# A change to a kernel

A Trainium2 kernel in raw Bass. Each change is traced through the code before it is run; then its result is given, and at the end why.

## The inputs

From the reference program:

~~~python
kernel_name = 'mk_cond_resid_d1_seqx_r4_55f2ae'
~~~

The reference program's inputs, by name, type and shape:

~~~text
x: float32 [128, 64, 256]
cond_256: float32 [128, 64]
L0_cond_Wq: float32 [256, 256]
L0_cond_Wk: float32 [256, 256]
L0_cond_Wv: float32 [256, 256]
L0_cond_Wo: float32 [256, 256]
L0_cond_g1w: float32 [256, 64]
L0_cond_g1b: float32 [256]
L0_cond_b1w: float32 [256, 64]
L0_cond_b1b: float32 [256]
L0_cond_g2w: float32 [256, 64]
L0_cond_g2b: float32 [256]
L0_cond_b2w: float32 [256, 64]
L0_cond_b2b: float32 [256]
L0_cond_gate_w: float32 [1024, 256]
L0_cond_hid_w: float32 [1024, 256]
L0_cond_out_w: float32 [256, 1024]
~~~

## The kernel

This version passes the check below. Parts that the changes do not touch are left out, as marked.

~~~python
from contextlib import ExitStack
import concourse.bass as bass
from concourse import mybir
ALU = mybir.AluOpType
ACT = mybir.ActivationFunctionType
AX_X = mybir.AxisListType.X
F32 = mybir.dt.float32
F32R = mybir.dt.float32r
P = 128
B, L, D = 128, 64, 256
DT = 64
HEADS, DH = 16, 16
HID = 4 * D
EPS = 1e-6
SEQS = 8
TOK = SEQS * L
TILES = B // SEQS
BLK = TOK // P
CH = D // P
PAIRS = HEADS // 2
ROWS = 2 * DH
CHUNKS = HID // P
TOGETHER = P // ROWS
ROUNDS = PAIRS // TOGETHER
KEPT = 4
FILL_K, FILL_STEP = 8, 4
GATE, HIDDEN, Y, PAIR = 0, 1, 2, 4
def conditioned_block(nc, x, condT, modT, attW, gateT, hidT, outT, consts, out):
    x_t = x.rearrange("(t k s) l c -> t (s l) k c", k=BLK, s=P // L)
    out_t = out.rearrange("(t k s) l c -> t (s l) k c", k=BLK, s=P // L)
    with ExitStack() as ctx:
        def sb(name, shape, dt=F32):
            return ctx.enter_context(nc.sbuf_tensor(name, shape, dt))
        def sem(name):
            return ctx.enter_context(nc.semaphore(name))
        ps = ctx.enter_context(nc.psum_tensor("ps", [P, 8, 512], F32))
        consts_sb = sb("consts_sb", [P, P + 4 + 4 * CH])
        ident = consts_sb[:, 0:P]
        head_mask = consts_sb[:, P:P + 2]
        own_head = consts_sb[:, P + 2:P + 4]
        mod_bias = consts_sb[:, P + 4:]
        shared = sb("shared", [P, 4, BLK * D])
        raw = shared[:, :, :].rearrange("p (a b) n -> p a (b n)", a=2)
        att_w_hi = sb("att_w_hi", [P, 4, CH, D], F32R)
# ... lines 45 to 62 left out
        xn1 = sb("xn1", [P, CH, TOK])
        xn1_hi = sb("xn1_hi", [P, CH, TOK], F32R)
        xn1_lo = sb("xn1_lo", [P, CH, TOK], F32R)
        queries = sb("queries", [P, CH, SEQS, 2, L])
        keys = sb("keys", [P, CH, TOK])
        values = sb("values", [P, BLK, D])
        row_max = sb("row_max", [P, TOGETHER, SEQS])
        probs = sb("probs", [P, TOGETHER, TOK])
        sums = sb("sums", [P, TOGETHER, SEQS])
        recip = sb("recip", [P, TOGETHER, SEQS])
        probsT = sb("probsT", [P, TOGETHER, TOK])
        attT = sb("attT_sum", [P, TOK])
        attT_hi = sb("attT_hi", [P, 2, TOK], F32R)
        attT_lo = sb("attT_lo", [P, 2, TOK], F32R)
        x_res = sb("x_res", [P, BLK, D])
# ... lines 78 to 93 left out
        mod_mm, mod_done, table_loaded, powers_set = map(sem, ["mod_mm", "mod_done", "table_loaded", "powers_set"])
# ... lines 95 to 98 left out
        q_mm, q_act_done, q_dve_done, k_mm, k_act_done, k_dve_done, v_mm, v_act_done, v_dve_done = map(
            sem, ["q_mm", "q_act_done", "q_dve_done", "k_mm", "k_act_done", "k_dve_done", "v_mm", "v_act_done",
                  "v_dve_done"])
        score_mm, max_done, shift_done, exp_done, summed, recip_done, divided, probsT_mm, probsT_done = map(
            sem, ["score_mm", "max_done", "shift_done", "exp_done", "summed", "recip_done", "divided", "probsT_mm",
                  "probsT_done"])
        pv_mm, attT_first, attT_done = map(sem, ["pv_mm", "attT_first", "attT_done"])
        attT_hi_done, attT_lo_done, proj_mm, x1_done, sum_done = map(
            sem, ["attT_hi_done", "attT_lo_done", "proj_mm", "x1_done", "sum_done"])
        ms2_done, mse2_done, inv2_done, scaled2, scaled2_rest = map(
# ... lines 109 to 114 left out
        def wait(eng, semaphore, count):
            if not isinstance(count, int) or count > 0:
                eng.wait_ge(semaphore, count)
# ... lines 118 to 125 left out
        def alone(t):
            return isinstance(t, int) and t == 0
        def bank_of(t, p):
            return GATE + p % TOGETHER if alone(t) and p >= TOGETHER else PAIR + p % TOGETHER
        def norm1_bank(u, c):
            return PAIR + 2 + c if isinstance(u, int) and u == 1 else GATE + c
        def k_bank(u, c):
            return (GATE, Y)[c] if alone(u) else PAIR + c
        def q_bank(u, c):
            return HIDDEN if alone(u) else GATE + c
        def v_bank(u, half):
            return (GATE, Y)[half] if alone(u) else PAIR + half
        def heads_of(r, head):
            return ps[:, PAIR + 2 * r:PAIR + 2 * r + 2, :].rearrange(
                "p s (k h q) -> p (s k) h q", h=2, q=L)[:, :, head, :]
        block = ctx.enter_context(nc.Block())
        @block.sync
        def _(sp):
            sp.dma_start(x_in[:, :, :], x_t[0]).then_inc(x_loaded, 16)
            sp.dma_start(mod_w, modT).then_inc(mod_in, 16)
            sp.dma_start(raw[:, 0, :], attW).then_inc(att_w_in, 16)
            sp.dma_start(raw[:, 1, :].rearrange("p (c n) -> p c n", c=CH),
                         gateT.rearrange("(c p) n -> p c n", p=P)).then_inc(gate_w_in, 16)
            sp.wait_ge(w_split, 2)
            sp.dma_start(raw[:, 0, :].rearrange("p (c n) -> p c n", c=CH),
                         hidT.rearrange("(c p) n -> p c n", p=P)).then_inc(hid_w_in, 16)
            sp.wait_ge(w_split, 3)
            sp.dma_start(raw[:, 1, :].rearrange("p (j n) -> p j n", j=CHUNKS),
                         outT.rearrange("(j p) n -> p j n", p=P)).then_inc(out_w_in, 16)
            def iteration(t, attend, mlp, finish, ahead):
                if finish and (attend or mlp):
                    sp.wait_ge(result_done, 2 * (t - 1))
                    sp.dma_start(out_t[t - 2], result[:, :, :]).then_inc(stored, 16)
                if finish and not (attend or mlp):
                    for half in range(2):
                        blocks = slice(2 * half, 2 * half + 2)
                        sp.wait_ge(result_done, 2 * (t - 1) - 1 + half)
                        sp.dma_start(out_t[t - 2, :, blocks, :], result[:, blocks, :]).then_inc(stored, 16)
                if ahead:
                    sp.wait_ge(x_res_done, t + 1)
                    sp.wait_ge(scaled1, t + 1)
                    sp.dma_start(x_in[:, :, :], x_t[t + 1]).then_inc(x_loaded, 16)
            over_tiles(sp, iteration)
            sp.wait_ge(stored, 16 * (TILES + 1))
        @block.gpsimd
        def _(pool):
            pool.memset(eps[:, :], EPS).then_inc(powers_set, 1)
            pool.memset(minus_half[:, :], -0.5).then_inc(powers_set, 1)
            pool.wait_ge(powers_set, 2)
            def inverse_rms(u, ms, ms_done, mse, mse_done, inv, inv_done, scaled):
                pool.wait_ge(ms_done, u + 1)
                nc.gpsimd.tensor_tensor(mse[:, :], ms[:, :], eps[:, :], ALU.add).then_inc(mse_done, 1)
                pool.wait_ge(mse_done, u + 1)
                wait(pool, scaled, u)
                nc.gpsimd.tensor_tensor(inv[:, :], mse[:, :], minus_half[:, :], ALU.pow).then_inc(inv_done, 1)
            def low_norm1(u, c):
                pool.wait_ge(xn1_hi_done, CH * u + c + 1)
                wait(pool, v_mm, 2 * u)
                nc.gpsimd.tensor_tensor(xn1_lo[:, c, :], xn1[:, c, :], xn1_hi[:, c, :].bitcast(F32),
                                        ALU.subtract).then_inc(xn1_lo_done, 1)
            def low_norm2(u):
                pool.wait_ge(xn2_hi_done, CH * u + 1)
                wait(pool, hid_mm, CHUNKS * u)
                nc.gpsimd.tensor_tensor(xn2_lo[:, 0, :], xn2[:, 0, :], xn2_hi[:, 0, :].bitcast(F32),
                                        ALU.subtract).then_inc(xn2_lo_first, 1)
            def low_hidden(u, j):
                pool.wait_ge(h_hi_done, CHUNKS * u + j + 1)
                wait(pool, down_mm, CHUNKS * u + j - KEPT + 1)
                nc.gpsimd.tensor_tensor(h_lo[:, j % KEPT, :], h[:, j % 2, :], h_hi[:, j % KEPT, :].bitcast(F32),
                                        ALU.subtract).then_inc(h_lo_done, 1)
            def divide(t, p):
                pool.wait_ge(recip_done, PAIRS * t + p + 1)
                own = probs[:, p % TOGETHER, :].rearrange("p (b k) -> p b k", k=L)
                nc.gpsimd.tensor_tensor(own, own, recip[:, p % TOGETHER, :].unsqueeze(2).to_broadcast([P, SEQS, L]),
                                        ALU.mult).then_inc(divided, 1)
            inverse_rms(0, ms1, ms1_done, mse1, mse1_done, inv1, inv1_done, scaled1)
            def low_weights(n, lo, hi, piece):
                pool.wait_ge(w_hi_done, n + 2)
                nc.gpsimd.tensor_tensor(lo, raw[:, piece, :], hi.bitcast(F32), ALU.subtract).then_inc(w_split, 1)
# ... lines 205 to 213 left out
            def sum_of_inputs(u):
                pool.wait_ge(x1_done, 2 * u + 2)
                wait(pool, result_done, 2 * u)
                nc.gpsimd.tensor_tensor(x_plus_x1[:, :, :], x1[:, :, :], x_res[:, :, :], ALU.add).then_inc(sum_done, 1)
# ... lines 218 to 300 left out
        def _(act):
# ... lines 302 to 306 left out
            def high_weights(n, landed, count, hi, piece):
                act.wait_ge(landed, count)
                nc.scalar.copy(hi, raw[:, piece, :]).then_inc(w_hi_done, 1)
            def mean_squares(u, src, ready, counts, squares, transposed, ms, ms_done):
                wait(act, transposed, CH * u)
                for k in range(BLK):
                    if k % 2 == 0:
                        act.wait_ge(ready, counts[k // 2])
                    last = nc.scalar.activation(squares[:, k, :], src[:, k, :], ACT.Square, scale=float(D) ** -0.5,
                                                accum_out=ms[:, k:k + 1])
                last.then_inc(ms_done, 1)
# ... lines 318 to 326 left out
            def second_norm1(u, bank):
                second_norm(u, 0, ps[:, bank, :], xT1_done, (xn1_lo_done, CH * u), xn1, xn1_second)
            def second_norm2(u):
                second_norm(u, 2, ps[:, PAIR + 3, :], xT2_done, (xn2_lo_second, u), xn2, xn2_second)
            def high_norm1(u, c):
                act.wait_ge((xn1_first, xn1_second)[c], u + 1)
                wait(act, v_mm, 2 * u)
                nc.scalar.copy(xn1_hi[:, c, :], xn1[:, c, :]).then_inc(xn1_hi_done, 1)
            def high_norm2(u, c):
                act.wait_ge((xn2_first, xn2_second)[c], u + 1)
                wait(act, hid_mm, CHUNKS * u)
                nc.scalar.copy(xn2_hi[:, c, :], xn2[:, c, :]).then_inc(xn2_hi_done, 1)
            def first_keys(u):
                act.wait_ge(k_mm, CH * u + 1)
                nc.scalar.copy(keys[:, 0, :], ps[:, k_bank(u, 0), :]).then_inc(k_act_done, 1)
            def first_queries(u):
                act.wait_ge(q_mm, CH * u + 1)
                for head in range(2):
                    last = nc.scalar.activation(queries[:, 0, :, head, :],
                                                ps[:, q_bank(u, 0), :].rearrange("p (b q) -> p b q", q=L), ACT.Copy,
                                                scale=head_mask[:, head:head + 1])
                last.then_inc(q_act_done, 1)
            def first_values(u):
                act.wait_ge(v_mm, 2 * u + 1)
                wait(act, pv_mm, ROUNDS * u)
                nc.scalar.copy(values[:, 0:2, :], ps[:, v_bank(u, 0), :].rearrange("p (k n) -> p k n", k=2)
                               ).then_inc(v_act_done, 1)
            def tanh(u, j):
                act.wait_ge(gate_mm, CHUNKS * u + j + 1)
                wait(act, h_done, CHUNKS * u + j)
                nc.scalar.activation(act_g[:, :], ps[:, GATE, :], ACT.Tanh, scale=0.5).then_inc(tanh_done, 1)
            def high_hidden(u, j):
                act.wait_ge(h_done, CHUNKS * u + j + 1)
                wait(act, down_mm, CHUNKS * u + j - KEPT + 1)
                nc.scalar.copy(h_hi[:, j % KEPT, :], h[:, j % 2, :]).then_inc(h_hi_done, 1)
            def exp(t, p):
                act.wait_ge(shift_done, PAIRS * t + p + 1)
                own = probs[:, p % TOGETHER, :]
                nc.scalar.activation(own, own, ACT.Exp).then_inc(exp_done, 1)
            def keep_transposed(t, p):
                act.wait_ge(probsT_mm, PAIRS * t + p + 1)
                wait(act, pv_mm, ROUNDS * t + p // TOGETHER)
                nc.scalar.copy(probsT[:, p % TOGETHER, :], ps[:, bank_of(t, p), :]).then_inc(probsT_done, 1)
            def first_heads(t, r):
                act.wait_ge(pv_mm, ROUNDS * t + r + 1)
                wait(act, attT_lo_done, ROUNDS * t + r)
                nc.scalar.activation(attT.rearrange("p (b q) -> p b q", q=L),
                                     heads_of(r, 0), ACT.Copy, scale=own_head[:, 0:1]).then_inc(attT_first, 1)
            def high_attention(t, r):
                act.wait_ge(attT_done, ROUNDS * t + r + 1)
                wait(act, proj_mm, 2 * t)
                nc.scalar.copy(attT_hi[:, r, :].rearrange("p (k s q) -> p s k q", s=2, q=L),
                               attT.rearrange("p (s k q) -> p s k q", s=2, q=L)).then_inc(attT_hi_done, 1)
            mean_squares(0, x_in, x_loaded, (16, 16), x_scaled1, xT1_done, ms1, ms1_done)
            act.wait_ge(att_w_in, 16)
            for part in range(2):
# ... lines 383 to 392 left out
            def scale_second(t):
                act.wait_ge(inv2_done, t + 1)
                act.wait_ge(ms2_done, t + 1)
                for k in range(BLK // 2):
                    last = nc.scalar.activation(x_scaled2[:, k, :], x1[:, k, :], ACT.Copy, scale=inv2[:, k:k + 1])
                last.then_inc(scaled2, 1)
            def keep_input(t):
                wait(act, sum_done, t)
                act.wait_ge(x_loaded, 16 * t + 16)
                nc.scalar.copy(x_res[:, :, :], x_in[:, :, :]).then_inc(x_res_done, 1)
            def first_tile(t, attend, mlp, finish, ahead):
# ... lines 404 to 416 left out
                high_weights(3, out_w_in, 16, out_w_hi[:, :, :].rearrange("p j n -> p (j n)"), 1)
                exp(t, 5)
                keep_transposed(t, 4)
                first_heads(t, 0)
                second_norm1(t + 1, norm1_bank(t + 1, 1))
                high_norm1(t + 1, 0)
                exp(t, 6)
                high_norm1(t + 1, 1)
                keep_transposed(t, 5)
                high_attention(t, 0)
                exp(t, 7)
                first_keys(t + 1)
                keep_transposed(t, 6)
                keep_transposed(t, 7)
                first_heads(t, 1)
                high_attention(t, 1)
                first_queries(t + 1)
                mean_squares(t, x1, x1_done, (2 * t + 1, 2 * t + 2), x_scaled2, xT2_done, ms2, ms2_done)
# ... lines 435 to 439 left out
            def last_tile(t, attend, mlp, finish, ahead):
# ... lines 441 to 457 left out
                keep_transposed(t, 3)
                high_hidden(t - 1, 4)
                tanh(t - 1, 5)
                first_heads(t, 0)
                exp(t, 4)
                high_attention(t, 0)
                exp(t, 5)
                tanh(t - 1, 6)
                exp(t, 6)
# ... lines 467 to 470 left out
                keep_transposed(t, 6)
                high_hidden(t - 1, 6)
                keep_transposed(t, 7)
                first_heads(t, 1)
                high_attention(t, 1)
                tanh(t - 1, 7)
                mean_squares(t, x1, x1_done, (2 * t + 1, 2 * t + 2), x_scaled2, xT2_done, ms2, ms2_done)
# ... lines 478 to 482 left out
            def iteration(t, attend, mlp, finish, ahead):
# ... lines 484 to 522 left out
                    tanh(t - 1, 5)
                    high_hidden(t - 1, 4)
                if attend:
                    first_heads(t, 0)
                if ahead:
                    second_norm1(t + 1, GATE + 1)
                    high_norm1(t + 1, 0)
# ... lines 530 to 543 left out
                if ahead:
                    first_keys(t + 1)
                if attend:
                    high_attention(t, 0)
                    keep_transposed(t, 6)
                    keep_transposed(t, 7)
                if ahead:
                    first_queries(t + 1)
                if attend:
                    first_heads(t, 1)
                    high_attention(t, 1)
                if mlp:
                    tanh(t - 1, 7)
# ... lines 557 to 571 left out
        def _(dve):
            def scale_rows(u, src, inv, inv_done, dst, transposed, scaled):
                dve.wait_ge(inv_done, u + 1)
                wait(dve, transposed, CH * u)
                for k in range(BLK):
                    last = nc.vector.tensor_scalar(dst[:, k, :], src[:, k, :], inv[:, k:k + 1], None, ALU.mult)
                last.then_inc(scaled, 1)
            def scale_second_rest(t):
                dve.wait_ge(inv2_done, t + 1)
                for k in range(BLK // 2, BLK):
                    last = nc.vector.tensor_scalar(x_scaled2[:, k, :], x1[:, k, :], inv2[:, k:k + 1], None, ALU.mult)
                last.then_inc(scaled2_rest, 1)
            def of_sequences(m, c, u):
                return mod[:, m, c, bass.ds(u * SEQS, SEQS)].unsqueeze(2).to_broadcast([P, SEQS, L])
# ... lines 586 to 591 left out
            def add_shift(u, m, xn, gained, done):
                dve.wait_ge(gained, u + 1)
                dst = xn[:, 0, :].rearrange("p (b q) -> p b q", q=L)
                nc.vector.tensor_tensor(dst, dst, of_sequences(m, 0, u), ALU.add).then_inc(done, 1)
            def first_norm1(u, bank):
                gain(u, 0, bank, xT1_done, xn1, (xn1_lo_done, CH * u), gained1)
                add_shift(u, 1, xn1, gained1, xn1_first)
            def first_norm2(u):
                gain(u, 2, PAIR + 2, xT2_done, xn2, (xn2_lo_first, u), gained2)
                add_shift(u, 3, xn2, gained2, xn2_first)
            def low_norm2(u):
                dve.wait_ge(xn2_hi_done, CH * u + 2)
                wait(dve, hid_mm, CHUNKS * u)
                nc.vector.tensor_tensor(xn2_lo[:, 1, :], xn2[:, 1, :], xn2_hi[:, 1, :].bitcast(F32),
                                        ALU.subtract).then_inc(xn2_lo_second, 1)
            def second_keys(u):
                dve.wait_ge(k_mm, CH * u + 2)
                nc.vector.tensor_copy(keys[:, 1, :], ps[:, k_bank(u, 1), :]).then_inc(k_dve_done, 1)
            def second_queries(u):
                dve.wait_ge(q_mm, CH * u + 2)
                for head in range(2):
                    last = nc.vector.tensor_scalar(
                        queries[:, 1, :, head, :], ps[:, q_bank(u, 1), :].rearrange("p (b q) -> p b q", q=L),
                        head_mask[:, head:head + 1], None, ALU.mult)
                last.then_inc(q_dve_done, 1)
            def second_values(u):
                dve.wait_ge(v_mm, 2 * u + 2)
                wait(dve, pv_mm, ROUNDS * u)
                nc.vector.tensor_copy(values[:, 2:4, :], ps[:, v_bank(u, 1), :].rearrange("p (k n) -> p k n", k=2)
                                      ).then_inc(v_dve_done, 1)
            def row_maxima(t, p):
                dve.wait_ge(score_mm, ROUNDS * t + p // TOGETHER + 1)
                nc.vector.tensor_reduce(row_max[:, p % TOGETHER, :],
                                        ps[:, bank_of(t, p), :].rearrange("p (b k) -> p b k", k=L),
                                        AX_X, ALU.max).then_inc(max_done, 1)
            def shift(t, p):
                dve.wait_ge(max_done, PAIRS * t + p + 1)
                wait(dve, probsT_mm, PAIRS * t + p - TOGETHER + 1)
                nc.vector.tensor_tensor(probs[:, p % TOGETHER, :].rearrange("p (b k) -> p b k", k=L),
                                        ps[:, bank_of(t, p), :].rearrange("p (b k) -> p b k", k=L),
                                        row_max[:, p % TOGETHER, :].unsqueeze(2).to_broadcast([P, SEQS, L]),
                                        ALU.subtract).then_inc(shift_done, 1)
            def reciprocals(t, p):
                dve.wait_ge(exp_done, PAIRS * t + p + 1)
                nc.vector.tensor_reduce(sums[:, p % TOGETHER, :],
                                        probs[:, p % TOGETHER, :].rearrange("p (b k) -> p b k", k=L),
                                        AX_X, ALU.add).then_inc(summed, 1)
                dve.wait_ge(summed, PAIRS * t + p + 1)
                wait(dve, divided, PAIRS * t + p - TOGETHER + 1)
                nc.vector.reciprocal(recip[:, p % TOGETHER, :], sums[:, p % TOGETHER, :]).then_inc(recip_done, 1)
            def second_heads(t, r):
                dve.wait_ge(attT_first, ROUNDS * t + r + 1)
                dst = attT.rearrange("p (b q) -> p b q", q=L)
                nc.vector.scalar_tensor_tensor(dst, heads_of(r, 1), own_head[:, 1:2], dst,
                                               ALU.mult, ALU.add).then_inc(attT_done, 1)
            def low_attention(t, r):
                dve.wait_ge(attT_hi_done, ROUNDS * t + r + 1)
                wait(dve, proj_mm, 2 * t)
                by_seq = "p (k s q) -> p s k q"
                for seq in range(2):
                    last = nc.vector.tensor_tensor(
                        attT_lo[:, r, :].rearrange(by_seq, s=2, q=L)[:, seq, :, :],
                        attT.rearrange("p (s k q) -> p s k q", s=2, q=L)[:, seq, :, :],
                        attT_hi[:, r, :].rearrange(by_seq, s=2, q=L)[:, seq, :, :].bitcast(F32), ALU.subtract)
                last.then_inc(attT_lo_done, 1)
            def silu(u, j):
                dve.wait_ge(tanh_done, CHUNKS * u + j + 1)
                nc.vector.scalar_tensor_tensor(act_g[:, :], act_g[:, :], 1.0, ps[:, GATE, :],
                                               ALU.add, ALU.mult).then_inc(silu_done, 1)
            def hidden(u, j):
                dve.wait_ge(silu_done, CHUNKS * u + j + 1)
                dve.wait_ge(hid_mm, CHUNKS * u + j + 1)
                wait(dve, h_lo_done, CHUNKS * u + j - 1)
                nc.vector.scalar_tensor_tensor(h[:, j % 2, :], act_g[:, :], 0.5, ps[:, HIDDEN, :],
                                               ALU.mult, ALU.mult).then_inc(h_done, 1)
# ... lines 667 to 692 left out
            def maxima_and_shift(t, p):
                row_maxima(t, p)
                shift(t, p)
            def act_and_gate(u, j):
                silu(u, j)
                hidden(u, j)
            def first_residual(t):
                wait(dve, sum_done, t)
                wait(dve, ms2_done, t)
                if isinstance(t, int) and t == 0:
                    dve.wait_ge(w_split, 5)
                dve.wait_ge(x_res_done, t + 1)
                for half in range(2):
                    dve.wait_ge(proj_mm, 2 * t + half + 1)
                    nc.vector.tensor_tensor(x1[:, 2 * half:2 * half + 2, :],
                                            ps[:, PAIR + 2 + half, :].rearrange("p (k n) -> p k n", k=2),
                                            x_res[:, 2 * half:2 * half + 2, :], ALU.add).then_inc(x1_done, 1)
            def first_tile(t, attend, mlp, finish, ahead):
# ... lines 711 to 734 left out
                row_maxima(t, 7)
                shift(t, 6)
                shift(t, 7)
                second_heads(t, 0)
                reciprocals(t, 6)
                reciprocals(t, 7)
                low_attention(t, 0)
                second_heads(t, 1)
                low_attention(t, 1)
                first_residual(t)
                second_keys(t + 1)
# ... lines 746 to 749 left out
            def last_tile(t, attend, mlp, finish, ahead):
# ... lines 751 to 771 left out
                reciprocals(t, 3)
                silu(t - 1, 4)
                hidden(t - 1, 4)
                second_heads(t, 0)
                silu(t - 1, 5)
                row_maxima(t, 4)
                row_maxima(t, 5)
# ... lines 779 to 786 left out
                shift(t, 7)
                reciprocals(t, 6)
                silu(t - 1, 6)
                low_attention(t, 0)
                hidden(t - 1, 6)
                reciprocals(t, 7)
                second_heads(t, 1)
                low_attention(t, 1)
                first_residual(t)
                silu(t - 1, 7)
# ... lines 797 to 799 left out
            def iteration(t, attend, mlp, finish, ahead):
# ... lines 801 to 843 left out
                    hidden(t - 1, 4)
                    silu(t - 1, 5)
                if attend:
                    second_heads(t, 0)
                if ahead:
                    scale_rows(t + 1, x_in, inv1, inv1_done, x_scaled1, xT1_done, scaled1)
                if mlp:
# ... lines 851 to 870 left out
                if attend:
                    reciprocals(t, 6)
                    reciprocals(t, 7)
                    low_attention(t, 0)
                if ahead:
                    second_queries(t + 1)
                if attend:
                    second_heads(t, 1)
                    low_attention(t, 1)
                if ahead:
                    second_keys(t + 1)
# ... lines 882 to 893 left out
        def _(pe):
            def three_passes(dst, a_hi, a_lo, b_hi, b_lo, first, last, skip=False):
                nc.tensor.matmul(dst, a_hi, b_hi, start=first, stop=False, skip_group_check=skip)
                nc.tensor.matmul(dst, a_hi, b_lo, start=False, stop=False, skip_group_check=skip)
                return nc.tensor.matmul(dst, a_lo, b_hi, start=False, stop=last, skip_group_check=skip)
# ... lines 899 to 914 left out
            def channel_major(m, c, dst):
                w = slice(c * P, (c + 1) * P)
                for i in range(CH):
                    nc.tensor.matmul(dst, att_w_hi[:, m, i, w], xn1_hi[:, i, :], start=i == 0, stop=False)
                    nc.tensor.matmul(dst, att_w_lo[:, m, i, w], xn1_hi[:, i, :], start=False, stop=False)
                for i in range(CH):
                    last = nc.tensor.matmul(dst, att_w_hi[:, m, i, w], xn1_lo[:, i, :], start=False, stop=i == CH - 1)
                return last
            def keep_clock_up(products, bank=Y + 1):
                for n in range(products):
                    nc.tensor.matmul(ps[:, bank, :], att_w_hi[:, 0, 0, 0:P],
                                     att_w_hi[:, 1, :, :].rearrange("p c n -> p (c n)"), start=True, stop=True)
            def project_k(u, c):
                pe.wait_ge(xn1_lo_done, CH * u + CH)
                wait(pe, probsT_done, PAIRS * (u - 1) + TOGETHER + c + 1)
                if isinstance(u, int) and u == 1:
                    pe.wait_ge(attT_done, 1)
                channel_major(1, c, ps[:, k_bank(u, c), :]).then_inc(k_mm, 1)
            def project_q(u, c):
                pe.wait_ge(xn1_lo_done, CH * u + CH)
                if alone(u):
                    wait(pe, q_act_done, c)
                if isinstance(u, int) and u == 1:
                    pe.wait_ge(probsT_done, TOGETHER + c + 1)
                wait(pe, (silu_done, h_done)[c], CHUNKS * (u - 1) - 1)
                channel_major(0, c, ps[:, q_bank(u, c), :]).then_inc(q_mm, 1)
            def project_v(u, half, probs_of=None):
                pe.wait_ge((k_act_done, k_dve_done)[half], u + 1)
                for k in (2 * half, 2 * half + 1):
                    tok = slice(k * P, (k + 1) * P)
                    for i in range(CH):
                        if probs_of is not None and k % 2 == 1 and i == CH - 1:
                            wait_for_probs(probs_of, 1)
                        last = three_passes(ps[:, v_bank(u, half), (k % 2) * D:(k % 2) * D + D],
                                            xn1_hi[:, i, tok], xn1_lo[:, i, tok],
                                            att_w_hi[:, 2, i, :], att_w_lo[:, 2, i, :], i == 0, i == CH - 1)
                last.then_inc(v_mm, 1)
            def scores(t, r):
                if alone(t):
                    pe.wait_ge((k_act_done, k_dve_done)[r], 1)
                    pe.wait_ge((q_act_done, q_dve_done)[r], 1)
                    if r == 1:
                        pe.wait_ge(v_act_done, 1)
                        pe.wait_ge(v_dve_done, 1)
                elif r == 0:
                    pe.wait_ge(k_act_done, t + 1)
                    pe.wait_ge(k_dve_done, t + 1)
                    pe.wait_ge(q_act_done, t + 1)
                    pe.wait_ge(q_dve_done, t + 1)
                    pe.wait_ge(v_act_done, t + 1)
                    pe.wait_ge(v_dve_done, t + 1)
                    wait(pe, gained2, t)
                    wait(pe, xn2_second, t)
                else:
                    pe.wait_ge(attT_done, ROUNDS * t + r)
                for b in range(SEQS):
                    tok = slice(b * L, (b + 1) * L)
                    for g in range(TOGETHER):
                        rows = slice(g * ROWS, g * ROWS + ROWS)
                        last = nc.tensor.matmul(ps[:, bank_of(t, TOGETHER * r + g), tok],
                                                queries[rows, r, b, :, :].rearrange("p h q -> p (h q)"),
                                                keys[rows, r, tok], start=True, stop=True)
                last.then_inc(score_mm, 1)
            def transpose_probs(t, p):
                pe.wait_ge(divided, PAIRS * t + p + 1)
                for k in range(BLK):
                    last = nc.tensor.transpose(ps[:, bank_of(t, p), k * P:(k + 1) * P],
                                               probs[:, p % TOGETHER, k * P:(k + 1) * P], ident)
                last.then_inc(probsT_mm, 1)
# ... lines 984 to 989 left out
                    pe.wait_ge(gained1, 2)
                    pe.wait_ge(xn1_second, 2)
            def values_probs(t, r):
                for k in range(BLK):
                    tok = slice(k * P, (k + 1) * P)
                    for seq in range(2):
                        rows = slice(seq * L, seq * L + L)
                        for g in range(TOGETHER):
                            chans = slice((TOGETHER * r + g) * ROWS, (TOGETHER * r + g + 1) * ROWS)
                            last = nc.tensor.matmul(ps[g * ROWS:(g + 1) * ROWS, PAIR + 2 * r + seq, tok],
                                                    values[rows, k, chans], probsT[rows, g, tok],
                                                    start=True, stop=True)
                last.then_inc(pv_mm, 1)
            def gate(u, j, probs_of=None):
                wait(pe, silu_done, CHUNKS * u + j)
                if j == 0:
                    pe.wait_ge(xn2_hi_done, CH * u + CH)
                w = slice(j * P, (j + 1) * P)
                for i in range(CH):
                    nc.tensor.matmul(ps[:, GATE, :], gate_w_hi[:, i, w], xn2_hi[:, i, :], start=i == 0, stop=False)
                    nc.tensor.matmul(ps[:, GATE, :], gate_w_lo[:, i, w], xn2_hi[:, i, :], start=False, stop=False)
                if j == 0:
                    pe.wait_ge(xn2_lo_first, u + 1)
                    pe.wait_ge(xn2_lo_second, u + 1)
                for i in range(CH):
                    if probs_of is not None and i == CH - 1:
                        wait_for_probs(probs_of, 0)
                    last = nc.tensor.matmul(ps[:, GATE, :], gate_w_hi[:, i, w], xn2_lo[:, i, :], start=False,
                                            stop=i == CH - 1)
                last.then_inc(gate_mm, 1)
# ... lines 1020 to 1029 left out
            def gate_hidden(u, j):
                gate(u, j)
                hid(u, j)
# ... lines 1033 to 1070 left out
            def first_tile(t, attend, mlp, finish, ahead):
# ... lines 1072 to 1074 left out
                scores(t, 0)
                project_q(0, 1)
                pe.wait_ge(w_split, 2)
                project_v(0, 0)
                project_v(0, 1)
                transpose_probs(t, 0)
                scores(0, 1)
                transpose_probs(t, 1)
# ... lines 1083 to 1253 left out
_NAMES = ["x", "condT", "modT", "attT", "gateT", "hidT", "outT", "consts"]
def kernel(**inputs):
# ... lines 1256 to 1261 left out
    biases = np.concatenate([a[m + "b"].reshape(CH, P).T for m in modulations], 1)
    head_of_row = (np.arange(P) // DH) % 2
    of_head = np.stack([(head_of_row == n) * 1.0 for n in range(2)], 1)
    shape_consts = np.concatenate([np.eye(P), of_head * 0.25, of_head], 1)
    laid = {
        "x": a["x"], "condT": a["cond_256"].T, "modT": np.stack([a[m + "w"].T for m in modulations], 1),
        "attT": att.reshape(P, 4 * CH * D), "gateT": a["gate_w"].T, "hidT": a["hid_w"].T, "outT": a["out_w"].T,
# ... lines 1269 to 1272 left out
    for name in _NAMES:
        v = np.ascontiguousarray(laid[name])
        arrays[f"in_{name}"] = v
        args.append(nc.dram_tensor(f"in_{name}", v.shape, mybir.dt.from_np(v.dtype), kind="ExternalInput").ap())
    args.append(nc.dram_tensor("out_0", (B, L, D), F32, kind="ExternalOutput").ap())
# ... lines 1278 to 1281 left out
~~~

## The check

Each version is built for the chip and then run in the instruction-level simulator with its race detector on. The run must end, and the outputs must be finite and agree with the reference within bounds. A version can fail by a data race, a semaphore race, a deadlock, NaN or inf, wrong values, a read of memory that it has not written, or a refusal by the build. The simulator fills memory that was never written with NaN and refuses most reads of bytes that still belong to an earlier tile.

## Change 1, to the kernel above

~~~diff
--- before.py
+++ after.py
@@ -34,11 +34,10 @@
         def sem(name):
             return ctx.enter_context(nc.semaphore(name))
         ps = ctx.enter_context(nc.psum_tensor("ps", [P, 8, 512], F32))
-        consts_sb = sb("consts_sb", [P, P + 4 + 4 * CH])
+        consts_sb = sb("consts_sb", [P, P + 2 + 4 * CH])
         ident = consts_sb[:, 0:P]
         head_mask = consts_sb[:, P:P + 2]
-        own_head = consts_sb[:, P + 2:P + 4]
-        mod_bias = consts_sb[:, P + 4:]
+        mod_bias = consts_sb[:, P + 2:]
         shared = sb("shared", [P, 4, BLK * D])
         raw = shared[:, :, :].rearrange("p (a b) n -> p a (b n)", a=2)
         att_w_hi = sb("att_w_hi", [P, 4, CH, D], F32R)
@@ -63,15 +62,14 @@
         xn1 = sb("xn1", [P, CH, TOK])
         xn1_hi = sb("xn1_hi", [P, CH, TOK], F32R)
         xn1_lo = sb("xn1_lo", [P, CH, TOK], F32R)
-        queries = sb("queries", [P, CH, SEQS, 2, L])
-        keys = sb("keys", [P, CH, TOK])
-        values = sb("values", [P, BLK, D])
+        queries = sb("queries", [P, CH, TOK])
+        keys = sb("keys", [P, CH, SEQS, 2, L])
+        values = sb("values", [P, SEQS, PAIRS, ROWS])
         row_max = sb("row_max", [P, TOGETHER, SEQS])
         probs = sb("probs", [P, TOGETHER, TOK])
         sums = sb("sums", [P, TOGETHER, SEQS])
         recip = sb("recip", [P, TOGETHER, SEQS])
         probsT = sb("probsT", [P, TOGETHER, TOK])
-        attT = sb("attT_sum", [P, TOK])
         attT_hi = sb("attT_hi", [P, 2, TOK], F32R)
         attT_lo = sb("attT_lo", [P, 2, TOK], F32R)
         x_res = sb("x_res", [P, BLK, D])
@@ -102,7 +100,7 @@
         score_mm, max_done, shift_done, exp_done, summed, recip_done, divided, probsT_mm, probsT_done = map(
             sem, ["score_mm", "max_done", "shift_done", "exp_done", "summed", "recip_done", "divided", "probsT_mm",
                   "probsT_done"])
-        pv_mm, attT_first, attT_done = map(sem, ["pv_mm", "attT_first", "attT_done"])
+        pv_mm, zeros_set = sem("pv_mm"), sem("zeros_set")
         attT_hi_done, attT_lo_done, proj_mm, x1_done, sum_done = map(
             sem, ["attT_hi_done", "attT_lo_done", "proj_mm", "x1_done", "sum_done"])
         ms2_done, mse2_done, inv2_done, scaled2, scaled2_rest = map(
@@ -134,10 +132,15 @@
         def q_bank(u, c):
             return HIDDEN if alone(u) else GATE + c
         def v_bank(u, half):
-            return (GATE, Y)[half] if alone(u) else PAIR + half
-        def heads_of(r, head):
-            return ps[:, PAIR + 2 * r:PAIR + 2 * r + 2, :].rearrange(
-                "p s (k h q) -> p (s k) h q", h=2, q=L)[:, :, head, :]
+            return Y + half if alone(u) else PAIR + half
+        def att_bank(r):
+            return PAIR + 2 * r
+        def values_of(u, seq, head):
+            return ps[seq * L:(seq + 1) * L, v_bank(u, 0):v_bank(u, 0) + 2, :].rearrange(
+                "p a (k n h d) -> p (a k) n h d", k=2, h=2, d=DH)[:, :, :, head, :]
+        def value_rows(seq, head):
+            return values[head * L:(head + 1) * L, :, :, :].rearrange(
+                "p (k s) n c -> p k s n c", s=2)[:, :, seq, :, head * DH:(head + 1) * DH]
         block = ctx.enter_context(nc.Block())
         @block.sync
         def _(sp):
@@ -171,6 +174,7 @@
         def _(pool):
             pool.memset(eps[:, :], EPS).then_inc(powers_set, 1)
             pool.memset(minus_half[:, :], -0.5).then_inc(powers_set, 1)
+            pool.memset(values[:, :, :, :], 0.0).then_inc(zeros_set, 1)
             pool.wait_ge(powers_set, 2)
             def inverse_rms(u, ms, ms_done, mse, mse_done, inv, inv_done, scaled):
                 pool.wait_ge(ms_done, u + 1)
@@ -338,19 +342,22 @@
                 nc.scalar.copy(xn2_hi[:, c, :], xn2[:, c, :]).then_inc(xn2_hi_done, 1)
             def first_keys(u):
                 act.wait_ge(k_mm, CH * u + 1)
-                nc.scalar.copy(keys[:, 0, :], ps[:, k_bank(u, 0), :]).then_inc(k_act_done, 1)
+                for head in range(2):
+                    last = nc.scalar.activation(keys[:, 0, :, head, :],
+                                                ps[:, k_bank(u, 0), :].rearrange("p (b q) -> p b q", q=L), ACT.Copy,
+                                                scale=head_mask[:, head:head + 1])
+                last.then_inc(k_act_done, 1)
             def first_queries(u):
                 act.wait_ge(q_mm, CH * u + 1)
+                nc.scalar.copy(queries[:, 0, :], ps[:, q_bank(u, 0), :]).then_inc(q_act_done, 1)
+            def first_values(u):
+                act.wait_ge(v_mm, 2 * u + 2)
+                wait(act, pv_mm, ROUNDS * u)
+                if alone(u):
+                    act.wait_ge(zeros_set, 1)
                 for head in range(2):
-                    last = nc.scalar.activation(queries[:, 0, :, head, :],
-                                                ps[:, q_bank(u, 0), :].rearrange("p (b q) -> p b q", q=L), ACT.Copy,
-                                                scale=head_mask[:, head:head + 1])
-                last.then_inc(q_act_done, 1)
-            def first_values(u):
-                act.wait_ge(v_mm, 2 * u + 1)
-                wait(act, pv_mm, ROUNDS * u)
-                nc.scalar.copy(values[:, 0:2, :], ps[:, v_bank(u, 0), :].rearrange("p (k n) -> p k n", k=2)
-                               ).then_inc(v_act_done, 1)
+                    last = nc.scalar.copy(value_rows(0, head), values_of(u, 0, head))
+                last.then_inc(v_act_done, 1)
             def tanh(u, j):
                 act.wait_ge(gate_mm, CHUNKS * u + j + 1)
                 wait(act, h_done, CHUNKS * u + j)
@@ -367,16 +374,10 @@
                 act.wait_ge(probsT_mm, PAIRS * t + p + 1)
                 wait(act, pv_mm, ROUNDS * t + p // TOGETHER)
                 nc.scalar.copy(probsT[:, p % TOGETHER, :], ps[:, bank_of(t, p), :]).then_inc(probsT_done, 1)
-            def first_heads(t, r):
+            def high_attention(t, r):
                 act.wait_ge(pv_mm, ROUNDS * t + r + 1)
-                wait(act, attT_lo_done, ROUNDS * t + r)
-                nc.scalar.activation(attT.rearrange("p (b q) -> p b q", q=L),
-                                     heads_of(r, 0), ACT.Copy, scale=own_head[:, 0:1]).then_inc(attT_first, 1)
-            def high_attention(t, r):
-                act.wait_ge(attT_done, ROUNDS * t + r + 1)
                 wait(act, proj_mm, 2 * t)
-                nc.scalar.copy(attT_hi[:, r, :].rearrange("p (k s q) -> p s k q", s=2, q=L),
-                               attT.rearrange("p (s k q) -> p s k q", s=2, q=L)).then_inc(attT_hi_done, 1)
+                nc.scalar.copy(attT_hi[:, r, :], ps[:, att_bank(r), :]).then_inc(attT_hi_done, 1)
             mean_squares(0, x_in, x_loaded, (16, 16), x_scaled1, xT1_done, ms1, ms1_done)
             act.wait_ge(att_w_in, 16)
             for part in range(2):
@@ -417,18 +418,16 @@
                 high_weights(3, out_w_in, 16, out_w_hi[:, :, :].rearrange("p j n -> p (j n)"), 1)
                 exp(t, 5)
                 keep_transposed(t, 4)
-                first_heads(t, 0)
+                high_attention(t, 0)
                 second_norm1(t + 1, norm1_bank(t + 1, 1))
                 high_norm1(t + 1, 0)
                 exp(t, 6)
                 high_norm1(t + 1, 1)
                 keep_transposed(t, 5)
-                high_attention(t, 0)
                 exp(t, 7)
                 first_keys(t + 1)
                 keep_transposed(t, 6)
                 keep_transposed(t, 7)
-                first_heads(t, 1)
                 high_attention(t, 1)
                 first_queries(t + 1)
                 mean_squares(t, x1, x1_done, (2 * t + 1, 2 * t + 2), x_scaled2, xT2_done, ms2, ms2_done)
@@ -458,9 +457,8 @@
                 keep_transposed(t, 3)
                 high_hidden(t - 1, 4)
                 tanh(t - 1, 5)
-                first_heads(t, 0)
+                high_attention(t, 0)
                 exp(t, 4)
-                high_attention(t, 0)
                 exp(t, 5)
                 tanh(t - 1, 6)
                 exp(t, 6)
@@ -471,7 +469,6 @@
                 keep_transposed(t, 6)
                 high_hidden(t - 1, 6)
                 keep_transposed(t, 7)
-                first_heads(t, 1)
                 high_attention(t, 1)
                 tanh(t - 1, 7)
                 mean_squares(t, x1, x1_done, (2 * t + 1, 2 * t + 2), x_scaled2, xT2_done, ms2, ms2_done)
@@ -523,7 +520,7 @@
                     tanh(t - 1, 5)
                     high_hidden(t - 1, 4)
                 if attend:
-                    first_heads(t, 0)
+                    high_attention(t, 0)
                 if ahead:
                     second_norm1(t + 1, GATE + 1)
                     high_norm1(t + 1, 0)
@@ -544,13 +541,11 @@
                 if ahead:
                     first_keys(t + 1)
                 if attend:
-                    high_attention(t, 0)
                     keep_transposed(t, 6)
                     keep_transposed(t, 7)
                 if ahead:
                     first_queries(t + 1)
                 if attend:
-                    first_heads(t, 1)
                     high_attention(t, 1)
                 if mlp:
                     tanh(t - 1, 7)
@@ -606,19 +601,22 @@
                                         ALU.subtract).then_inc(xn2_lo_second, 1)
             def second_keys(u):
                 dve.wait_ge(k_mm, CH * u + 2)
-                nc.vector.tensor_copy(keys[:, 1, :], ps[:, k_bank(u, 1), :]).then_inc(k_dve_done, 1)
+                for head in range(2):
+                    last = nc.vector.tensor_scalar(
+                        keys[:, 1, :, head, :], ps[:, k_bank(u, 1), :].rearrange("p (b q) -> p b q", q=L),
+                        head_mask[:, head:head + 1], None, ALU.mult)
+                last.then_inc(k_dve_done, 1)
             def second_queries(u):
                 dve.wait_ge(q_mm, CH * u + 2)
-                for head in range(2):
-                    last = nc.vector.tensor_scalar(
-                        queries[:, 1, :, head, :], ps[:, q_bank(u, 1), :].rearrange("p (b q) -> p b q", q=L),
-                        head_mask[:, head:head + 1], None, ALU.mult)
-                last.then_inc(q_dve_done, 1)
+                nc.vector.tensor_copy(queries[:, 1, :], ps[:, q_bank(u, 1), :]).then_inc(q_dve_done, 1)
             def second_values(u):
                 dve.wait_ge(v_mm, 2 * u + 2)
                 wait(dve, pv_mm, ROUNDS * u)
-                nc.vector.tensor_copy(values[:, 2:4, :], ps[:, v_bank(u, 1), :].rearrange("p (k n) -> p k n", k=2)
-                                      ).then_inc(v_dve_done, 1)
+                if alone(u):
+                    dve.wait_ge(zeros_set, 1)
+                for head in range(2):
+                    last = nc.vector.tensor_copy(value_rows(1, head), values_of(u, 1, head))
+                last.then_inc(v_dve_done, 1)
             def row_maxima(t, p):
                 dve.wait_ge(score_mm, ROUNDS * t + p // TOGETHER + 1)
                 nc.vector.tensor_reduce(row_max[:, p % TOGETHER, :],
@@ -639,21 +637,11 @@
                 dve.wait_ge(summed, PAIRS * t + p + 1)
                 wait(dve, divided, PAIRS * t + p - TOGETHER + 1)
                 nc.vector.reciprocal(recip[:, p % TOGETHER, :], sums[:, p % TOGETHER, :]).then_inc(recip_done, 1)
-            def second_heads(t, r):
-                dve.wait_ge(attT_first, ROUNDS * t + r + 1)
-                dst = attT.rearrange("p (b q) -> p b q", q=L)
-                nc.vector.scalar_tensor_tensor(dst, heads_of(r, 1), own_head[:, 1:2], dst,
-                                               ALU.mult, ALU.add).then_inc(attT_done, 1)
             def low_attention(t, r):
                 dve.wait_ge(attT_hi_done, ROUNDS * t + r + 1)
                 wait(dve, proj_mm, 2 * t)
-                by_seq = "p (k s q) -> p s k q"
-                for seq in range(2):
-                    last = nc.vector.tensor_tensor(
-                        attT_lo[:, r, :].rearrange(by_seq, s=2, q=L)[:, seq, :, :],
-                        attT.rearrange("p (s k q) -> p s k q", s=2, q=L)[:, seq, :, :],
-                        attT_hi[:, r, :].rearrange(by_seq, s=2, q=L)[:, seq, :, :].bitcast(F32), ALU.subtract)
-                last.then_inc(attT_lo_done, 1)
+                nc.vector.tensor_tensor(attT_lo[:, r, :], ps[:, att_bank(r), :], attT_hi[:, r, :].bitcast(F32),
+                                        ALU.subtract).then_inc(attT_lo_done, 1)
             def silu(u, j):
                 dve.wait_ge(tanh_done, CHUNKS * u + j + 1)
                 nc.vector.scalar_tensor_tensor(act_g[:, :], act_g[:, :], 1.0, ps[:, GATE, :],
@@ -735,11 +723,9 @@
                 row_maxima(t, 7)
                 shift(t, 6)
                 shift(t, 7)
-                second_heads(t, 0)
+                low_attention(t, 0)
                 reciprocals(t, 6)
                 reciprocals(t, 7)
-                low_attention(t, 0)
-                second_heads(t, 1)
                 low_attention(t, 1)
                 first_residual(t)
                 second_keys(t + 1)
@@ -772,7 +758,7 @@
                 reciprocals(t, 3)
                 silu(t - 1, 4)
                 hidden(t - 1, 4)
-                second_heads(t, 0)
+                low_attention(t, 0)
                 silu(t - 1, 5)
                 row_maxima(t, 4)
                 row_maxima(t, 5)
@@ -787,10 +773,8 @@
                 shift(t, 7)
                 reciprocals(t, 6)
                 silu(t - 1, 6)
-                low_attention(t, 0)
                 hidden(t - 1, 6)
                 reciprocals(t, 7)
-                second_heads(t, 1)
                 low_attention(t, 1)
                 first_residual(t)
                 silu(t - 1, 7)
@@ -844,7 +828,7 @@
                     hidden(t - 1, 4)
                     silu(t - 1, 5)
                 if attend:
-                    second_heads(t, 0)
+                    low_attention(t, 0)
                 if ahead:
                     scale_rows(t + 1, x_in, inv1, inv1_done, x_scaled1, xT1_done, scaled1)
                 if mlp:
@@ -871,11 +855,9 @@
                 if attend:
                     reciprocals(t, 6)
                     reciprocals(t, 7)
-                    low_attention(t, 0)
                 if ahead:
                     second_queries(t + 1)
                 if attend:
-                    second_heads(t, 1)
                     low_attention(t, 1)
                 if ahead:
                     second_keys(t + 1)
@@ -928,7 +910,7 @@
                 pe.wait_ge(xn1_lo_done, CH * u + CH)
                 wait(pe, probsT_done, PAIRS * (u - 1) + TOGETHER + c + 1)
                 if isinstance(u, int) and u == 1:
-                    pe.wait_ge(attT_done, 1)
+                    pe.wait_ge(attT_lo_done, 1)
                 channel_major(1, c, ps[:, k_bank(u, c), :]).then_inc(k_mm, 1)
             def project_q(u, c):
                 pe.wait_ge(xn1_lo_done, CH * u + CH)
@@ -939,7 +921,10 @@
                 wait(pe, (silu_done, h_done)[c], CHUNKS * (u - 1) - 1)
                 channel_major(0, c, ps[:, q_bank(u, c), :]).then_inc(q_mm, 1)
             def project_v(u, half, probs_of=None):
-                pe.wait_ge((k_act_done, k_dve_done)[half], u + 1)
+                if not alone(u):
+                    pe.wait_ge((k_act_done, k_dve_done)[half], u + 1)
+                elif half == 0:
+                    pe.wait_ge(k_dve_done, 1)
                 for k in (2 * half, 2 * half + 1):
                     tok = slice(k * P, (k + 1) * P)
                     for i in range(CH):
@@ -966,14 +951,16 @@
                     wait(pe, gained2, t)
                     wait(pe, xn2_second, t)
                 else:
-                    pe.wait_ge(attT_done, ROUNDS * t + r)
+                    pe.wait_ge(attT_lo_done, ROUNDS * t + r)
                 for b in range(SEQS):
-                    tok = slice(b * L, (b + 1) * L)
+                    k, seq = divmod(b, 2)
                     for g in range(TOGETHER):
                         rows = slice(g * ROWS, g * ROWS + ROWS)
-                        last = nc.tensor.matmul(ps[:, bank_of(t, TOGETHER * r + g), tok],
-                                                queries[rows, r, b, :, :].rearrange("p h q -> p (h q)"),
-                                                keys[rows, r, tok], start=True, stop=True)
+                        last = nc.tensor.matmul(ps[seq * L:(seq + 1) * L, bank_of(t, TOGETHER * r + g),
+                                                   k * P:(k + 1) * P],
+                                                queries[rows, r, b * L:(b + 1) * L],
+                                                keys[rows, r, b, :, :].rearrange("p h q -> p (h q)"),
+                                                start=True, stop=True)
                 last.then_inc(score_mm, 1)
             def transpose_probs(t, p):
                 pe.wait_ge(divided, PAIRS * t + p + 1)
@@ -990,15 +977,12 @@
                     pe.wait_ge(gained1, 2)
                     pe.wait_ge(xn1_second, 2)
             def values_probs(t, r):
-                for k in range(BLK):
-                    tok = slice(k * P, (k + 1) * P)
-                    for seq in range(2):
-                        rows = slice(seq * L, seq * L + L)
-                        for g in range(TOGETHER):
-                            chans = slice((TOGETHER * r + g) * ROWS, (TOGETHER * r + g + 1) * ROWS)
-                            last = nc.tensor.matmul(ps[g * ROWS:(g + 1) * ROWS, PAIR + 2 * r + seq, tok],
-                                                    values[rows, k, chans], probsT[rows, g, tok],
-                                                    start=True, stop=True)
+                for b in range(SEQS):
+                    tok = slice(b * L, (b + 1) * L)
+                    for g in range(TOGETHER):
+                        last = nc.tensor.matmul(ps[g * ROWS:(g + 1) * ROWS, att_bank(r), tok],
+                                                values[:, b, TOGETHER * r + g, :], probsT[:, g, tok],
+                                                start=True, stop=True)
                 last.then_inc(pv_mm, 1)
             def gate(u, j, probs_of=None):
                 wait(pe, silu_done, CHUNKS * u + j)
@@ -1075,8 +1059,8 @@
                 scores(t, 0)
                 project_q(0, 1)
                 pe.wait_ge(w_split, 2)
+                project_v(0, 1)
                 project_v(0, 0)
-                project_v(0, 1)
                 transpose_probs(t, 0)
                 scores(0, 1)
                 transpose_probs(t, 1)
@@ -1262,7 +1246,7 @@
     biases = np.concatenate([a[m + "b"].reshape(CH, P).T for m in modulations], 1)
     head_of_row = (np.arange(P) // DH) % 2
     of_head = np.stack([(head_of_row == n) * 1.0 for n in range(2)], 1)
-    shape_consts = np.concatenate([np.eye(P), of_head * 0.25, of_head], 1)
+    shape_consts = np.concatenate([np.eye(P), of_head * 0.25], 1)
     laid = {
         "x": a["x"], "condT": a["cond_256"].T, "modT": np.stack([a[m + "w"].T for m in modulations], 1),
         "attT": att.reshape(P, 4 * CH * D), "gateT": a["gate_w"].T, "hidT": a["hid_w"].T, "outT": a["out_w"].T,
~~~

### Trace

1. Hunks in order.
- `consts_sb` narrows by 2 columns; `own_head` goes; `mod_bias` starts at P+2.
- `queries` becomes [P, CH, TOK], `keys` [P, CH, SEQS, 2, L], `values` [P, SEQS, PAIRS, ROWS]; `attT` goes.
- `attT_first` and `attT_done` go; `zeros_set` comes.
- `v_bank` for tile 0 becomes banks 2, 3; `att_bank(r)` is 4, 6; `values_of` and `value_rows` are new.
- Pool gains a memset of `values`.
- ACT: keys masked, queries plain, values scattered per head; `first_heads` goes; `high_attention` reads PSUM and moves earlier for r=0.
- DVE: the mirror changes; `second_heads` goes; `low_attention` reads PSUM and moves.
- PE: `project_k`, `project_v` and `scores` waits; `scores` and `values_probs` operands; the order of `project_v(0, ...)`.
- Host: `shape_consts` loses two columns.

2. Constants. Columns are 128 + 2 + 8 = 138; the host builds eye (128) and `of_head * 0.25` (2), plus biases for four modulations of CH = 2 columns. The join with the biases is in left-out lines of `kernel`. `own_head` had only the two removed users among printed lines.

3. Scores layout. For b=0: k=0, seq=0, output partitions 0..63, columns 0..127; for b=3: k=1, seq=1, partitions 64..127, columns 128..255; for b=7: columns 384..511. The stationary operand is `queries[rows, r, b * L:(b + 1) * L]` (32 x 64), the moving one 32 x 128 keys. Row p of a bank is (seq, q), column (k, head, key). Keys carry the head mask times 0.25, so each 64-column group is one head's score. `row_maxima`, `shift` and `reciprocals` group by k=L, which is one head of one sequence. Right.

4. Do row tiles collide in a bank? Row tile g writes `bank_of(t, TOGETHER * r + g)`, so four row tiles have four banks. The Trainium skill's page on PSUM warns about different row tiles in one bank and quadrant; that does not arise. Each product starts and stops its own group, so cleared bits lose nothing.

5. Transpose and values. A 128-column block k turns into partitions (head, key) and columns (seq, q), so `probsT[:, g, tok]` with tok = b*64 is sequence b's queries. `values[:, b, pair, :]` must hold head h's 16 channels on partitions 64h..64h+63 and zero elsewhere. `values_of` reads partitions seq*64.., with (a k) = block 0..3, n = pair, h, d: channel n*32 + h*16 + d. `value_rows` addresses b = 2k + seq, channels head*16.. . Both shapes are 64 x 4 x 8 x 16, three free dims; a stride of 512 and 256 merges in (a k). Output rows g*32 + h*16 + d match the channel order, and columns are already (k s q), which the removed rearrange used to produce.

6. Are the copies legal? With seq=0, head=1, input starts at partition 0 and output at 64. The Trainium skill's VectorE page tracks input and output start quadrants separately, so a shift is an expressible operand; both starts are quadrant multiples. Two banks in one read: the advanced-details page allows multiple PSUM banks per instruction. ACT reads partitions 0..63 and DVE 64..127 of the same banks, thus different quadrants, which do not collide.

7. Zeros. Who writes the off-head half of `values` before PE reads? Pool's memset raises `zeros_set`; ACT and DVE wait for it when `alone(u)`, and `scores(0, 1)` waits `v_act_done` and `v_dve_done`. Later tiles rewrite the same own-head bytes only. ACT writes even b, DVE odd b: disjoint. Reuse is guarded by `wait(act, pv_mm, ROUNDS * u)` and its DVE twin. Covered.

8. Tile 0 banks. Keys sit in 0 and 2, queries in 1. `project_v(0, 1)` writes bank 3 with no keys wait; bank 3 holds no keys. `project_v(0, 0)` writes bank 2 after `k_dve_done` 1, the reader of bank 2. Could `keep_clock_up`, default bank 3, overwrite values? From `project_v(0, 1)` to `scores(0, 1)` only `transpose_probs(t, 0)` intervenes, in bank 4, and `scores(0, 1)` waits for both values copies. Bank 0's keys read was ordered by `scores(0, 0)`'s `k_act_done` wait. An earlier non-PE reader of bank 3 would be in left-out lines.

9. Does `first_values` waiting `v_mm` 2u+2 deadlock? For u=0 both products are issued before `transpose_probs(t, 0)`, needing only `w_split` 2 and `k_dve_done`. For u>=1 it already waited for `pv_mm` 2u, hence after `keep_transposed(t, 7)`. `second_values` already needed both halves. The exact place of `first_values` on ACT is left out, as is the PE order between halves; no printed cycle appears.

10. Removed `attT` waits. `first_heads` waited `pv_mm`; `high_attention` now does. The `attT_lo_done` wait protected `attT`, which is gone. `low_attention` waits `attT_hi_done`, so its PSUM read and the ACT read of the same bank are ordered. `attT_hi` and `attT_lo` keep `wait(..., proj_mm, 2 * t)`. Moved earlier, that asks only for the preceding tile's projection.

11. Reuse of bank 4. For t=1, r=1 `scores` waits `attT_lo_done` 3, i.e. `low_attention(1, 0)` finished, after `high_attention(1, 0)`. `project_k(1, c)` waits `attT_lo_done` 1 before banks 4, 5. For a middle t, 2t+1 likewise. DVE issues `low_attention(t, 0)` where `second_heads` stood, and ACT's `high_attention(t, 0)` stands at `first_heads`, so the wait chain PV, ACT, DVE, scores closes.

12. Reuse of bank 6. `low_attention(t, 1)` now reads bank 6, while `first_residual` shows projection output in `PAIR + 2 + half`, 6 and 7. Can `project_out` write bank 6 before that read ends? Before, the last bank-6 reader was `second_heads`, ahead of `attT_hi_done`; a start on `attT_hi_done` alone would now race. `project_out` is left out. The low half is an operand of the projection, and `three_passes` issues its low-part product third without an inner wait, which points to a low wait ahead, but it is not printed. Open, not a finding.

13. Tile-0 r=1 PV writes bank 6 behind `gained1` 2 and `xn1_second` 2, printed. `values_probs` columns run 0..511 for g = 0..3, so all 128 partitions read by `high_attention` are written.

14. Space: `keys` and `values` grow 4 KiB each, `queries` shrinks 4 KiB, `attT` frees 2 KiB: about +2 KiB. The total cannot be formed.

15. Forecast. Layout, zero padding, waits and bank reuse all close in printed lines. The riskiest new access is the DVE read of bank 4 or 6 in `low_attention`; for bank 4 `pe.wait_ge(attT_lo_done, ROUNDS * t + r)` closes it, for bank 6 the closing line would be in `project_out`, leaving a possible race as the main doubt. A pass is expected.

Verdict before the run: it passes the check (chance of passing: 77 in 100).

### Result

The version passed the check.

## Why change 1 passed

A near version failed with a data race:

~~~text
RaceCondition: Serialization hazard (Pool instruction with Q7 core 4 writing SBUF partitions 64-79 then Pool instruction with Q7 core 0 writing SBUF partitions 64-79): the earlier instruction is Pool instruction #6 and engine Pool is only synchronized with Pool instructions through #4 when the current instruction issues; two Q7 cores both reading, or both writing, the same 16 SBUF partitions at the same time can corrupt data and hang the Pool engine (seen on trn2 hardware). Make the Pool engine wait for the earlier instruction's completion before it issues the current one.
Earlier instruction:
[cut]
~~~

From that version to this one:

~~~diff
--- before.py
+++ after.py
@@ -175,7 +175,5 @@
             pool.memset(eps[:, :], EPS).then_inc(powers_set, 1)
             pool.memset(minus_half[:, :], -0.5).then_inc(powers_set, 1)
-            for head in range(2):
-                other = slice((1 - head) * DH, (2 - head) * DH)
-                pool.memset(values[head * L:(head + 1) * L, :, :, other], 0.0).then_inc(zeros_set, 1)
+            pool.memset(values[:, :, :, :], 0.0).then_inc(zeros_set, 1)
             pool.wait_ge(powers_set, 2)
             def inverse_rms(u, ms, ms_done, mse, mse_done, inv, inv_done, scaled):
@@ -356,4 +354,6 @@
                 act.wait_ge(v_mm, 2 * u + 2)
                 wait(act, pv_mm, ROUNDS * u)
+                if alone(u):
+                    act.wait_ge(zeros_set, 1)
                 for head in range(2):
                     last = nc.scalar.copy(value_rows(0, head), values_of(u, 0, head))
@@ -613,4 +613,6 @@
                 dve.wait_ge(v_mm, 2 * u + 2)
                 wait(dve, pv_mm, ROUNDS * u)
+                if alone(u):
+                    dve.wait_ge(zeros_set, 1)
                 for head in range(2):
                     last = nc.vector.tensor_copy(value_rows(1, head), values_of(u, 1, head))
@@ -976,6 +978,4 @@
                     pe.wait_ge(xn1_second, 2)
             def values_probs(t, r):
-                if alone(t) and r == 0:
-                    pe.wait_ge(zeros_set, 2)
                 for b in range(SEQS):
                     tok = slice(b * L, (b + 1) * L)
~~~

The likeliest place to break was zeroing `values` on Pool. `pool.memset(values[:, :, :, :], 0.0)` starts at partition 0, so each Q7 core keeps the 16 partitions it has in other Pool work starting there.

The near version zeroed per head, with `values[head * L:(head + 1) * L, :, :, other]`. For head 1 the operand starts at partition 64, so core 0 serves 64–79. The message sets that against core 4 writing 64–79 in Pool instruction #6, with Pool synchronized only through #4. The earlier operand is not named. It is likely the `eps` or the `minus_half` memset, both issued just before with no wait on them yet, since the head-0 memset covers only 0–63. The rule, from the message, is that two cores must not both write the same 16 partitions unless Pool first waits for the earlier instruction; different tensors do not excuse it.

The full memset also zeroes the bytes that the copies fill. So the memset must be complete before the tile-0 copies, which `act.wait_ge(zeros_set, 1)` and `dve.wait_ge(zeros_set, 1)` make sure of. They replace the PE's `pe.wait_ge(zeros_set, 2)`, because `scores(0, 1)` waits for `v_act_done` and `v_dve_done`, before the values product. Omitting these two waits was not run.

On a chip. No chip run of this version is shown, and a pass in the simulator leaves that open.

The trace in hindsight. The forecast was right. Step 7 decided half of it: it ordered the memset before the copies and the PE. No step looked at the memset's neighbours on Pool, so the start-0 operand that avoids the near version's race went unremarked.

Step 8 is false in "only `transpose_probs(t, 0)` intervenes": `project_v(0, 0)` also follows `project_v(0, 1)`, writing bank 2, so bank 3 still stands.

Steps 2, 8, 9 and 12 rested partly on left-out lines and said so. Step 13 did not: the head of the function holding `pe.wait_ge(gained1, 2)` is left out, so tying it to the r=1 product is a guess. Step 15 is false in "all close in printed lines": step 12 had left bank 6 open, and steps 8 and 9 leaned on left-out lines. In the simulator the pass settles bank 6 in step 12, bank 3 in step 8 and the cycle in step 9.

To carry over. When a Pool memset is added or split by partition range, count its Q7 cores from the operand's start partition and compare them with earlier Pool instructions not yet waited for. If it is widened over bytes other engines fill, check that those writers wait for it.
